# A change to a kernel

A Trainium2 kernel in raw Bass. Each change is traced through the code before it is run; then its result is given, and at the end why.

## The inputs

From the reference program:

~~~python
kernel_name = 'mk_xattn_ffn_d2_seqx_r4_e7d21c'
~~~

The reference program's inputs, by name, type and shape:

~~~text
x: float32 [4, 1024, 256]
ctx_1024: float32 [4, 154, 256]
mask_Bx1x1xS2_ik0: int32 [4, 1, 1, 154]
L0_xattn_W: float32 [256, 512]
L0_xattn_b: float32 [256]
L0_ffn_Wg: float32 [8, 256]
L0_ffn_W1: float32 [8, 512, 256]
L0_ffn_W2: float32 [8, 256, 512]
L0_ffn_W3: float32 [8, 512, 256]
L1_xattn_W_out: float32 [256, 256]
L1_ffn_w_gate: float32 [768, 256]
L1_ffn_w_up: float32 [768, 256]
L1_ffn_w_down: float32 [256, 768]
~~~

## The kernel

This version passes the check below. Parts that the changes do not touch are left out, as marked.

~~~python
from contextlib import ExitStack
import numpy as np
# ... lines 3 to 8 stand in the diff
I16 = mybir.dt.int16
U16 = mybir.dt.uint16
ALU = mybir.AluOpType
ACT = mybir.ActivationFunctionType
AX = mybir.AxisListType
P = 128
B, L, D = 4, 1024, 256
N = B * L
NT = N // P
BT = L // P
DC = D // P
S2 = 154
SR = S2 - P
E, CAP, H = 8, 512, 512
HC = H // P
CT = CAP // P
SEG = P // E
ROW = D + E
HEADS, HD = 16, 16
HI = 768
HIC = HI // P
QB = 32
EPS = 1e-5
STEP = 4
NS = NT // STEP
C_ID, C_BLK, C_TRI = 0, P, 2 * P
# ... lines 35 to 40 left out
C_ONE = C_TILE + 2 * P
# ... lines 42 to 62 left out
class Chain:
    def __init__(self, eng, sem):
        self.eng, self.sem, self.n = eng, sem, 0
    def step(self, ins):
        ins.then_inc(self.sem, 1)
        self.n += 1
    def wait(self):
        self.eng.wait_ge(self.sem, self.n)
    def link(self, ins):
        self.step(ins)
        self.wait()
# ... lines 74 to 101 left out
def build(nc, a, out, dump=None):
    with ExitStack() as ctx:
        def sem(name):
            return ctx.enter_context(nc.semaphore(name))
        def sb(stack, name, shape, dt=F32):
            return stack.enter_context(nc.sbuf_tensor(name, shape, dt))
# ... lines 108 to 113 left out
        def global_max(dve, ch, n, turned, at):
            ch.link(dve.tensor_reduce(amax[:], am[:, 0:n], AX.X, ALU.max))
            dve.wait_ge(turned, at + 1)
            ch.link(dve.tensor_reduce(am1[:], bank[3][0:1, 0:P], AX.X, ALU.max))
        def spread_max(pe, chain, turned, first):
            pe.wait_ge(chain, first)
            pe.transpose(bank[3][0:1, 0:P], amax[:], ident).then_inc(turned, 1)
            pe.wait_ge(chain, first + 1)
            pe.matmul(bank[3][:, 512:513], ones[0:1, :], am1[:], start=True, stop=True).then_inc(turned, 1)
        cst = sb(ctx, "cst", [P, C_END])
        ident = cst[:, C_ID:C_ID + P]
        ones = cst[:, C_ONE:C_ONE + P]
        x1 = sb(ctx, "x1", [P, NT, D])
        stats = sb(ctx, "stats", [P, NT, 6])
        mean = sb(ctx, "mean", [P, NT])
        rstd = sb(ctx, "rstd", [P, NT])
# ... lines 130 to 141 left out
        xr = sb(resid, "xr", [P, NT, D])
# ... lines 143 to 147 left out
        scores = sb(l0, "scores", [P, NT, E])
        with ExitStack() as st:
            wx2T = sb(st, "wx2T", [P, DC, D])
            b_bc = sb(st, "b_bc", [P, D])
            ctx_lo = sb(st, "ctx_lo", [P, B, D])
            ctx_hi = sb(st, "ctx_hi", [SR, B, D])
# ... lines 154 to 162 left out
                def _(sp):
                    sp.dma_start(cst[:], a["cst"]).then_inc(cst_in, 16)
                    for b in range(B):
                        sp.dma_start(xr[:, b * BT:(b + 1) * BT, :],
                                     tiles(a["x"])[:, b * BT:(b + 1) * BT, :]).then_inc(x_in[b], 16)
# ... lines 168 to 219 left out
                def _(pool):
                    for b in range(B):
                        pool.wait_ge(x_in[b], 16)
                        pool.wait_ge(bias_bc, b + 1)
                        t = slice(b * BT, (b + 1) * BT)
                        pool.tensor_tensor(x1[:, t, :], xr[:, t, :],
                                           bias[:, b:b + 1, :].broadcast_to([P, BT, D]), ALU.add).then_inc(x1_pre, 1)
        b_xn, b_t, b_xnT, b_mm, b_x1, b_st = (sem(n) for n in ("b_xn", "b_t", "b_xnT", "b_mm", "b_x1", "b_st"))
        b_dve, b_root, b_var = sem("b_dve"), sem("b_root"), sem("b_var")
        with nc.Block() as block:
# ... lines 230 to 252 left out
            def _(pe):
                pe.sem_inc(b_t, 2)
                def turned(s, i):
                    pe.wait_ge(b_xn, s * STEP + STEP)
                    pe.wait_ge(b_xnT, s + 1)
                    for k in range(STEP):
                        for c in range(DC):
                            mm = pe.transpose(bank[i][:, (k * DC + c) * P:(k * DC + c + 1) * P],
                                              xn[i][:, k, c * P:(c + 1) * P], ident)
                    mm.then_inc(b_t, 1)
# ... lines 263 to 285 left out
        with nc.Block() as block:
# ... lines 287 to 315 left out
            def _(pe):
                pe.sem_inc(c_t, 2)
                def turned(s, i):
                    pe.wait_ge(c_xn, s * STEP + STEP)
                    pe.wait_ge(c_xnT, s + 1)
                    for k in range(STEP):
                        for c in range(DC):
                            mm = pe.transpose(bank[i][:, (k * DC + c) * P:(k * DC + c + 1) * P],
                                              xn[i][:, k, c * P:(c + 1) * P], ident)
                    mm.then_inc(c_t, 1)
# ... lines 326 to 335 left out
            def _(act):
                act.sem_inc(c_xnT, 2)
                def copied(s, i):
                    act.wait_ge(c_t, s + 3)
                    act.copy(xnT[i][:].rearrange("p k c t -> p (k c t)"), bank[i][:, :]).then_inc(c_xnT, 1)
                act.preload_act_table(ACT.Exp)
                paired(act, NS, copied)
# ... lines 343 to 455 left out
                def _(act):
                    act.wait_ge(d_dve, 12)
                    act.activation(v[:], sg[:], ACT.Exp, bias=negmax).then_inc(d_act, 1)
# ... lines 459 to 493 left out
        with ExitStack() as st:
# ... lines 495 to 509 left out
            with nc.Block() as block:
                @block.sync
                def _(sp):
                    def weights(e, i):
                        sp.wait_ge(e_y, e + 1)
                        sp.dma_start(w1[i][:], a["w1T"][bass.ds(e, 1)].rearrange("o (c p) h -> p (o c) h", p=P)).then_inc(e_w[i], 16)
                        sp.dma_start(w3[i][:], a["w3T"][bass.ds(e, 1)].rearrange("o (c p) h -> p (o c) h", p=P)).then_inc(e_w[i], 16)
                        sp.dma_start(w2[i][:], a["w2T"][bass.ds(e, 1)].rearrange("o (c p) d -> p (o c) d", p=P)).then_inc(e_w[i], 16)
                    paired(sp, E, weights)
# ... lines 519 to 559 left out
                def _(act):
                    act.sem_inc(e_xc, 1)
                    def copied(e, i):
                        act.wait_ge(e_xT, e + 3)
                        act.copy(xgT[i][:].rearrange("p c t -> p (c t)"), bank[0][:, :]).then_inc(e_xc, 1)
# ... lines 565 to 573 left out
                def _(pe):
                    pe.sem_inc(e_xT, 2)
                    pe.sem_inc(e_y, 2)
                    def turned(e, i):
# ... lines 578 to 602 left out
        with ExitStack() as st:
# ... lines 604 to 608 left out
            f_in = [sem(f"f_in{b}") for b in range(B)]
            f_w, f_dve, f_st, f_root, f_var, f_wq, f_wt = (sem(n) for n in ("f_w", "f_dve", "f_st", "f_root", "f_var", "f_wq", "f_wt"))
            wblk = wn[:].rearrange("p (n q) -> p n q", q=QB)
            with nc.Block() as block:
                @block.sync
                def _(sp):
                    for b in range(B):
                        t = slice(b * BT, (b + 1) * BT)
                        sp.dma_start(xr[:, t, :], tiles(x2_dram)[:, t, :]).then_inc(f_in[b], 16)
                @block.scalar
                def _(act):
                    at = 0
# ... lines 621 to 628 left out
                def _(dve):
                    ch = Chain(dve, f_dve)
                    dve.wait_ge(f_w, 48)
                    ch.link(dve.tensor_reduce(wmax[:], wblk, AX.X, ALU.max, apply_absolute_value=True))
                    ch.link(dve.tensor_scalar(wmax[:], wmax[:], 1.0 / 7, 1e-12, ALU.mult, ALU.max))
                    ch.link(dve.reciprocal(winv[:], wmax[:]))
                    ch.link(dve.tensor_tensor(wi[:].rearrange("p (n q) -> p n q", q=QB), wblk,
                                              winv[:].unsqueeze(2).broadcast_to([P, NW // QB, QB]), ALU.mult))
                    dve.tensor_tensor(wblk, wi[:].rearrange("p (n q) -> p n q", q=QB),
                                      wmax[:].unsqueeze(2).broadcast_to([P, NW // QB, QB]), ALU.mult).then_inc(f_wq, 1)
                    for b in range(B):
                        dve.wait_ge(f_in[b], 16)
                        with dve.Fori(b * BT, (b + 1) * BT, 1) as t:
                            dve.bn_stats(stats[:, t, :], xr[:, t, :]).then_inc(f_st, 1)
                    dve.wait_ge(f_st, NT)
                    norm_variance(dve, ch, stats, mean[:], var[:], tmp[:])
                    dve.engine_nop().then_inc(f_var, 1)
                    dve.wait_ge(f_root, 1)
                    norm_rstd(dve, ch, root[:], var[:], rstd[:], tmp[:])
                    for i, wT in enumerate((wupT, wgateT)):
# ... lines 649 to 653 left out
                        dve.tensor_copy(wdownT[:, g * 3:g * 3 + 3, :], bank[g][:, 0:3 * D].rearrange("p (c d) -> p c d", c=3)).then_inc(f_dve, 1)
                @block.tensor
                def _(pe):
                    pe.wait_ge(f_wq, 1)
                    for i in range(2):
                        for c in range(DC):
                            for n in range(HIC):
                                w = wn[:, i * HIC * D + n * D + c * P:i * HIC * D + n * D + (c + 1) * P]
                                mm = pe.transpose(bank[i * DC + c][:, n * P:(n + 1) * P], w, ident)
                            mm.then_inc(f_wt, 1)
                    pe.wait_ge(f_dve, 18)
                    for g in range(2):
                        for c in range(3):
                            for n in range(DC):
                                at = 2 * HIC * D + n * HI + (g * 3 + c) * P
                                mm = pe.transpose(bank[g][:, c * D + n * P:c * D + (n + 1) * P], wn[:, at:at + P], ident)
                        mm.then_inc(f_wt, 1)
        if dump == 2:
            return finish(nc, out, xr, sem)
# ... lines 673 to 681 stand in the diff
            mk_lo, mk_rr, mk_hi = sb(st, "mk_lo", [P, B], I32), sb(st, "mk_rr", [RR, B], I32), sb(st, "mk_hi", [SR, B], I32)
            va_lo, va_rr, va_hi = sb(st, "va_lo", [P, B]), sb(st, "va_rr", [RR, B]), sb(st, "va_hi", [SR, B])
# ... lines 684 to 717 stand in the diff
                    sp.dma_start(ctx_lo[:], a["ctx"][:, 0:P, :].rearrange("b s d -> s b d")).then_inc(g_in, 16)
                    sp.dma_start(ctx_hi[:], a["ctx"][:, P:S2, :].rearrange("b s d -> s b d")).then_inc(g_in, 16)
                    sp.dma_start(woT[:], a["woT"].rearrange("(c p) e -> p c e", p=P)).then_inc(g_in, 16)
                    sp.dma_start(tailones[:], a["tail"]).then_inc(g_in, 16)
                    sp.dma_start(mk_lo[:], a["maskT"][0:P, :]).then_inc(g_mk, 16)
# ... lines 723 to 763 stand in the diff
                        ch.link(dve.tensor_tensor(bi[:], va[:], anyv[0:n, :], ALU.subtract))
# ... lines 765 to 962 stand in the diff
        MAGIC = 1.5 * 2.0 ** 23
        xqT = x1[:].rearrange("p t d -> p (t d)").rearrange("p (c t) -> p c t", c=DC)
        with ExitStack() as st:
            xn = [sb(st, f"hxn{i}", [P, STEP, D]) for i in range(2)]
            h_x3, h_dve, h_st, h_var, h_root, h_xn, h_am, h_pe, h_xq, h_t, h_xqT = (
                sem("h_" + n) for n in "x3 dve st var root xn am pe xq t xqT".split())
            with nc.Block() as block:
                @block.sync
                def _(sp):
                    for b in range(B):
                        t = slice(b * BT, (b + 1) * BT)
                        sp.dma_start(tiles(x3_dram)[:, t, :], xr[:, t, :]).then_inc(h_x3, 16)
                    sp.wait_ge(h_x3, 16 * B)
                @block.vector
                def _(dve):
                    ch = Chain(dve, h_dve)
                    with dve.Fori(0, NT, 1) as t:
                        dve.bn_stats(stats[:, t, :], xr[:, t, :]).then_inc(h_st, 1)
                    dve.wait_ge(h_st, NT)
                    norm_variance(dve, ch, stats, mean[:], var[:], tmp[:])
                    dve.engine_nop().then_inc(h_var, 1)
                    dve.wait_ge(h_root, 1)
                    norm_rstd(dve, ch, root[:], var[:], rstd[:], tmp[:])
                    def normed(s, i):
                        for k in range(STEP):
                            t = s * STEP + k
                            dve.tensor_scalar(xn[i][:, k, :], xr[:, t, :], mean[:, bass.ds(t, 1)], rstd[:, bass.ds(t, 1)],
                                              ALU.subtract, ALU.mult).then_inc(h_xn, 1)
                    def largest(s, i):
# ... lines 992 to 994 left out
                        dve.tensor_reduce(am[:, bass.ds(s, 1)], xn[i][:], AX.XY, ALU.max,
                                          apply_absolute_value=True).then_inc(h_am, 1)
                    dve.sem_inc(h_am, 2)
# ... lines 998 to 1002 left out
                    ch.link(dve.reciprocal(qs[:, 1:2], qs[:, 0:1]))
                    def quantized(s, i):
# ... lines 1005 to 1007 left out
                        dve.tensor_scalar(xn[i][:], xn[i][:], qs[:, 1:2], MAGIC, ALU.mult, ALU.add).then_inc(h_xq, 1)
                    paired(dve, NS, quantized)
                @block.scalar
                def _(act):
# ... lines 1012 to 1014 left out
                    act.sem_inc(h_xqT, 2)
# ... lines 1016 to 1021 left out
                def _(pe):
                    spread_max(pe, h_dve, h_pe, 13)
                    pe.sem_inc(h_t, 2)
                    def turned(s, i):
# ... lines 1026 to 1041 left out
        for stage, wT in (("up", wupT), ("gate", wgateT)):
            i_mm, i_f, i_am, i_dve, i_pe, i_q = (sem(f"{stage}_" + n) for n in "mm f am dve pe q".split())
            with nc.Block() as block:
                @block.tensor
                def _(pe):
                    pe.sem_inc(i_f, PAIRS)
# ... lines 1048 to 1057 left out
                def _(act):
                    with act.Fori(0, NB_, 1) as s:
                        for j in range(PAIRS):
                            act.wait_ge(i_mm, s * PAIRS + j + 1)
                            act.copy(fb[:, j * 2:j * 2 + 2, bass.ds(s * TB_, TB_)],
                                     bank[j][:].rearrange("p (m t) -> p m t", m=2)).then_inc(i_f, 1)
                @block.vector
                def _(dve):
                    ch = Chain(dve, i_dve)
                    with dve.Fori(0, NB_, 1) as s:
                        for j in range(PAIRS):
                            dve.wait_ge(i_f, s * PAIRS + j + 1 + PAIRS)
                            dve.tensor_reduce(am[:, bass.ds(s * PAIRS + j, 1)], fb[:, j * 2:j * 2 + 2, bass.ds(s * TB_, TB_)],
                                              AX.XY, ALU.max, apply_absolute_value=True).then_inc(i_am, 1)
# ... lines 1072 to 1074 left out
                    at = 2 if stage == "up" else 4
# ... lines 1076 to 1136 left out
                def _(act):
                    act.preload_act_table(ACT.Sigmoid)
                    def sigmoid(n, i):
                        act.wait_ge(k_gq, n + 1)
                        act.wait_ge(k_g, n + 1)
                        act.activation(sg[i], gq[i], ACT.Sigmoid, scale=qs[:, 4:5]).then_inc(k_sg, 1)
                    paired(act, NC, sigmoid)
                @block.tensor
                def _(pe):
                    spread_max(pe, k_dve, k_pe, 1)
                    spread_max(pe, k_dve, k_pe, 1 + 1 + 5 + 1)
        upst.close()
        with ExitStack() as st:
            oi = [sb(st, f"oi{i}", [P, HIC, TB_], I16) for i in range(2)]
            oq = [x1[:].rearrange("p t d -> p (t d)")[:, i * 3072:(i + 1) * 3072].rearrange("p (c t) -> p c t", c=HIC) for i in range(2)]
            x3 = [sb(st, f"x3_{i}", [P, STEP, D]) for i in range(2)]
# ... lines 1153 to 1184 left out
                def _(act):
                    act.sem_inc(m_q, 2)
                    def widened(s, i):
                        act.wait_ge(m_i, s + 1)
                        act.wait_ge(m_mm, s + 1)
                        act.copy(oq[i], oi[i][:]).then_inc(m_q, 1)
                    paired(act, NB_, widened)
# ... lines 1192 to 1208 left out
        def _(sp):
            sp.dma_start(out.rearrange("(t p) d -> p t d", p=P), buf[:]).then_inc(o, 16)
            sp.wait_ge(o, 16)
    return nc
def kernel(x, ctx_1024, mask_Bx1x1xS2_ik0, L0_xattn_W, L0_xattn_b, L0_ffn_Wg, L0_ffn_W1, L0_ffn_W2, L0_ffn_W3,
# ... lines 1214 to 1216 left out
    def turned(w):
        return np.ascontiguousarray(np.swapaxes(np.asarray(w), -1, -2))
# ... lines 1219 to 1238 left out
~~~

## The check

Each version is built for the chip and then run in the instruction-level simulator with its race detector on. The run must end, and the outputs must be finite and agree with the reference within bounds. A version can fail by a data race, a semaphore race, a deadlock, NaN or inf, wrong values, a read of memory that it has not written, or a refusal by the build. The simulator fills memory that was never written with NaN and refuses most reads of bytes that still belong to an earlier tile. The race detector takes semaphore waits and drains, with what follows from them, as order. Queue order serves between TensorE's matmuls and transposes, except in the row-tile case below; on another engine it does not order a compute instruction's write after an earlier compute instruction's read, whatever the distance. It also counts as data races, when nothing orders them, two engines on one PSUM bank and 32-partition quadrant, reads included; two matmuls from different row tiles of one tiling mode into one bank and quadrant; and two Pool instructions in which different Q7 cores both read or both write the same 16 partitions, the cores being counted from each operand's start partition. A wait on an engine's compute instruction covers its earlier compute instructions. Most reads of SBUF or PSUM bytes last written under another tensor's name are refused, padding included.

## Change 1, to the kernel above

~~~diff
--- before.py
+++ after.py
@@ -3,6 +3,7 @@
 import concourse.bass as bass
 from concourse import mybir
 F32 = mybir.dt.float32
+F32R = mybir.dt.float32r
 BF16 = mybir.dt.bfloat16
 I32 = mybir.dt.int32
 U32 = mybir.dt.uint32
@@ -673,9 +674,13 @@
         with ExitStack() as st:
             QT = 4
             QN = QT * P
+            NQ = N // QN
             G, GH = 4, 4
-            HW = 32
             RR = GH * SR
+            SW = 64
+            PR = HEADS // 2
+            MROW = 3 * HD
+            MW = 32
             woT = sb(st, "woT", [P, DC, D])
             ctx_lo = sb(st, "actx_lo", [P, B, D])
             ctx_hi = sb(st, "actx_hi", [SR, B, D])
@@ -684,34 +689,36 @@
             sc_lo, sc_rr = sb(st, "sc_lo", [P, B]), sb(st, "sc_rr", [RR, B])
             bi_lo, bi_rr, bi_hi = sb(st, "bi_lo", [P, B]), sb(st, "bi_rr", [RR, B]), sb(st, "bi_hi", [SR, B])
             anyv = sb(st, "anyv", [P, B])
-            kx_lo = sb(st, "kx_lo", [P, HEADS, HW])
-            kx_hi = sb(st, "kx_hi", [SR, HEADS, HW])
-            K = [sb(st, f"K{i}", [P, G, GH, P]) for i in range(2)]
-            Kr = [sb(st, f"Kr{i}", [P, G, GH, SR]) for i in range(2)]
+            kx = [sb(st, f"kx{n}", [n, HEADS, SW], F32R) for n in (P, SR)]
+            kxb = [sb(st, f"kxb{n}", [n, HEADS, MW], BF16) for n in (P, SR)]
+            K = [sb(st, f"K{i}", [P, PR, 2, P], F32R) for i in range(2)]
+            Kr = [sb(st, f"Kr{i}", [P, PR, RR], F32R) for i in range(2)]
             Kb = [sb(st, f"Kb{i}", [P, G, GH, S2], BF16) for i in range(2)]
-            V = [sb(st, f"V{i}", [P, HEADS, HW]) for i in range(2)]
-            Vr = [sb(st, f"Vr{i}", [RR, G, GH, HW]) for i in range(2)]
-            q = sb(st, "q", [P, QT, HEADS, HW])
-            qb = sb(st, "qb", [P, QT, HEADS, HW], BF16)
+            V = [sb(st, f"V{i}", [P, PR, 2, 2 * HD]) for i in range(2)]
+            Vr = [sb(st, f"Vr{i}", [RR, G, GH, HD]) for i in range(2)]
+            mcol = [sb(st, f"mcol{i}", [P, 4]) for i in range(2)]
+            ones2 = sb(st, "ones2", [P, 2, 2 * HD])
+            tailones = sb(st, "tailones", [RR, GH * HD])
+            q = sb(st, "q", [P, QT, HEADS, HD])
+            qb = sb(st, "qb", [P, QT, HEADS, MW], BF16)
+            qx = sb(st, "qx", [P, QT, HEADS, SW], F32R)
             qTb = sb(st, "qTb", [P, QT, G, P], BF16)
-            qT = sb(st, "qT", [P, G, QT, P])
+            qT = sb(st, "qT", [P, PR, QT, P], F32R)
             pr = [sb(st, f"pr{i}", [P, QN]) for i in range(2)]
-            o_sb = sb(st, "o_sb", [P, G, QN])
-            mcol = [sb(st, f"mcol{i}", [P, 4]) for i in range(2)]
-            rec = sb(st, "rec", [P, HEADS])
-            att = [sb(st, f"att{i}", [P, D]) for i in range(2)]
-            attT = [sb(st, f"attT{i}", [P, DC, P]) for i in range(2)]
-            tailones = sb(st, "tailones", [RR, GH * HD])
+            rec = sb(st, "rec", [P, QN])
+            attT = [sb(st, f"attT{i}", [P, QN]) for i in range(2)]
             identb = sb(st, "identb", [P, P], BF16)
-            g_in, g_dve, g_mk, g_any, g_pool = (sem(n) for n in ("g_in", "g_dve", "g_mk", "g_any", "g_pool"))
-            g_mc = sem("g_mc")
+            identr = sb(st, "identr", [P, P], F32R)
+            g_in, g_dve, g_mk, g_any, g_pool, g_set = (sem(n) for n in ("g_in", "g_dve", "g_mk", "g_any", "g_pool", "g_set"))
+            (g_q, g_qb, g_qx, g_tb, g_qTb, g_mx, g_red, g_tf, g_qTa, g_qTd, g_s, g_p, g_pv, g_n, g_pj, g_x3, g_kx, g_kt,
+             g_K, g_mc, g_done, g_go) = (sem("g_" + n) for n in (
+                "q qb qx tb qTb mx red tf qTa qTd s p pv n pj x3 kx kt K mc done go".split()))
             g_vr = [sem(f"g_vr{i}") for i in range(2)]
-            (g_kx, g_kt, g_K, g_v, g_q, g_qb, g_qTb, g_tb, g_mx, g_red, g_tf, g_qT, g_s, g_p, g_pv, g_o, g_ot, g_att,
-             g_at, g_attT, g_pj, g_x3, g_done) = (sem("g_" + n + "_n") for n in (
-                "kx kt K v q qb qTb tb mx red tf qT s p pv o ot att at attT pj x3 done".split()))
             TB, MX, SP_, OO = bank
             half = 512
             units = G * (GH + 1)
+            NKX, NKE = 12, 16
+            MAX_AT = 4
             with nc.Block() as block:
                 @block.sync
                 def _(sp):
@@ -723,41 +730,19 @@
                     sp.dma_start(mk_hi[:], a["maskT"][P:S2, :]).then_inc(g_mk, 16)
                     for h in range(GH):
                         sp.dma_start(mk_rr[h * SR:(h + 1) * SR, :], a["maskT"][P:S2, :]).then_inc(g_mk, 16)
-                    sp.wait_ge(g_pool, 14)
-                    with sp.Fori(0, B // 2, 1) as i:
-                        for b in range(2):
-                            sp.wait_ge(g_done, i * 2 + (b + 1))
-                            for h in range(GH):
-                                sp.dma_start(Vr[b][h * SR:(h + 1) * SR, :, h, 0:HD],
-                                             a["ctx"][bass.ds(i * 2 + b, 1), P:S2, :].rearrange("o s (g h d) -> (o s) g h d", g=G, h=GH)[:, :, h, :]
-                                             ).then_inc(g_vr[b], 16)
+                    sp.wait_ge(g_in, 64)
                 @block.gpsimd
                 def _(pool):
-                    def put(ins):
-                        ins.then_inc(g_pool, 1)
-                    for i in range(2):
-                        put(pool.memset(K[i][:], 0.0))
-                        put(pool.memset(Kr[i][:], 0.0))
-                        put(pool.memset(Kb[i][:], 0.0))
-                        put(pool.memset(V[i][:], 1.0))
-                        put(pool.memset(Vr[i][:], 0.0))
-                        put(pool.memset(kx_lo[:] if i == 0 else kx_hi[:], 0.0))
-                        put(pool.memset(q[:], 0.0) if i == 0 else pool.memset(qb[:], 0.0))
+                    for t in (*K, *Kr, *Kb, *V, *kx, *kxb, qx, qb, ones2):
+                        pool.memset(t[:].bitcast(F32) if t.dtype == F32R else t[:], 0.0).then_inc(g_pool, 1)
                 @block.vector
                 def _(dve):
                     ch = Chain(dve, g_dve)
-                    dve.wait_ge(g_pool, 14)
-                    ch.step(dve.memset(kx_lo[:, :, HD:HD + 1], 1.0))
-                    ch.step(dve.memset(kx_hi[:, :, HD:HD + 1], 1.0))
-                    ch.step(dve.memset(qb[:, :, :, HD + 1:HD + 2], 1.0))
-                    ch.step(dve.tensor_copy(identb[:], ident))
-                    dve.wait_ge(g_in, 64)
-                    for i in range(2):
-                        ch.step(dve.tensor_copy(Vr[i][:, :, :, HD:HW],
-                                                tailones[:].unsqueeze(1).broadcast_to([RR, G, GH * HD]).rearrange("r g (h d) -> r g h d", h=GH)))
                     dve.wait_ge(g_mk, 16 * 6)
                     for m, va in ((mk_lo, va_lo), (mk_hi, va_hi), (mk_rr, va_rr)):
                         ch.step(dve.tensor_scalar(va[:], m[:], 0.0, None, ALU.not_equal))
+                    ch.step(dve.tensor_copy(identb[:], ident))
+                    ch.step(dve.tensor_copy(identr[:], ident))
                     dve.wait_ge(g_any, 1)
                     ch.link(dve.tensor_scalar(anyv[:], TB[:, 0:B], 0.0, None, ALU.is_gt))
                     for va, bi, n in ((va_lo, bi_lo, P), (va_hi, bi_hi, SR), (va_rr, bi_rr, RR)):
@@ -765,198 +750,282 @@
                         ch.link(dve.tensor_scalar(bi[:], bi[:], 1e20, None, ALU.mult))
                     for va, s_ in ((va_lo, sc_lo), (va_rr, sc_rr)):
                         ch.link(dve.tensor_scalar(s_[:], va[:], 1.0 / 16, None, ALU.mult))
-                    dve.sem_inc(g_done, 2)
-                    def keys(b, i):
-                        dve.tensor_copy(kx_lo[:, :, 0:HD], ctx_lo[:, bass.ds(b, 1), :].rearrange("p o (h d) -> p (o h) d", d=HD)).then_inc(g_kx, 1)
-                        dve.tensor_copy(kx_hi[:, :, 0:HD], ctx_hi[:, bass.ds(b, 1), :].rearrange("p o (h d) -> p (o h) d", d=HD)).then_inc(g_kx, 1)
-                        dve.tensor_copy(kx_lo[:, :, HD + 1:HD + 2], bi_lo[:, bass.ds(b, 1)].unsqueeze(1).broadcast_to([P, HEADS, 1])).then_inc(g_kx, 1)
-                        dve.tensor_copy(kx_hi[:, :, HD + 1:HD + 2], bi_hi[:, bass.ds(b, 1)].unsqueeze(1).broadcast_to([SR, HEADS, 1])).then_inc(g_kx, 1)
-                        dve.tensor_copy(V[i][:, :, 0:HD], ctx_lo[:, bass.ds(b, 1), :].rearrange("p o (h d) -> p (o h) d", d=HD)).then_inc(g_v, 1)
+                    dve.wait_ge(g_pool, 15)
+                    for t in kx:
+                        ch.step(dve.tensor_copy(t[:, :, MROW:MROW + 1], ones[0:t.shape[0], 0:HEADS].unsqueeze(2)))
+                    ch.step(dve.memset(qb[:, :, :, HD:HD + 1], 1.0))
+                    for h in range(2):
+                        ch.step(dve.memset(ones2[:, h, h * HD:(h + 1) * HD], 1.0))
+                    ch.wait()
+                @block.tensor
+                def _(pe):
+                    pe.wait_ge(g_dve, 3)
+                    pe.matmul(TB[:, 0:B], ones, va_lo[:], start=True, stop=False)
+                    pe.matmul(TB[:, 0:B], ones[0:SR, :], va_hi[:], start=False, stop=True).then_inc(g_any, 1)
+            def blocks(eng, first, key_prep, body):
+                first()
+                with eng.Fori(0, B // 2, 1) as i:
+                    for b in range(2):
+                        bb = i * 2 + b
+                        for r in range(2):
+                            s = bb * 2 + r
+                            body(s, b, r, s + 1 if (b, r) != (1, 1) else i * -4 + 4)
+                            if r == 0:
+                                key_prep(bb + 1, 1 - b, bb + 1 if b == 0 else i * -2 + 2)
+            with nc.Block() as block:
+                @block.sync
+                def _(sp):
+                    def tails(b, i, at):
+                        sp.wait_ge(g_done, b + 1)
+                        for h in range(GH):
+                            sp.dma_start(Vr[i][h * SR:(h + 1) * SR, :, h, :],
+                                         a["ctx"][bass.ds(at, 1), P:S2, :].rearrange("o s (g h d) -> (o s) g h d", g=G, h=GH)[:, :, h, :]
+                                         ).then_inc(g_vr[i], 16)
+                    blocks(sp, lambda: tails(0, 0, 0), tails, lambda s, b, r, nx: None)
+                    sp.wait_ge(g_vr[0], 16 * GH * 3)
+                    sp.wait_ge(g_vr[1], 16 * GH * 2)
+                @block.gpsimd
+                def _(pool):
+                    def keys(b, i, at):
+                        pool.wait_ge(g_kt, b + 1)
+                        pool.wait_ge(g_done, b + 1)
+                        pool.sem_inc(g_go, 1)
+                        for n, (c, bi) in enumerate(((ctx_lo, bi_lo), (ctx_hi, bi_hi))):
+                            k = c[:, bass.ds(at, 1), :].rearrange("p o (h d) -> p (o h) d", d=HD)
+                            pool.tensor_copy(kx[n][:, :, 0:HD], k).then_inc(g_kx, 1)
+                            pool.tensor_copy(kx[n][:, :, HD:2 * HD], k).then_inc(g_kx, 1)
+                            pool.tensor_copy(kxb[n][:, :, 0:HD], k).then_inc(g_kx, 1)
+                            pool.tensor_copy(kxb[n][:, :, HD:HD + 1], bi[:, bass.ds(at, 1)].unsqueeze(1).broadcast_to([bi.shape[0], HEADS, 1])).then_inc(g_kx, 1)
+                            pool.wait_ge(g_kx, b * NKX + n * 5 + 1)
+                            pool.sem_inc(g_go, 1)
+                            pool.tensor_tensor(kx[n][:, :, 2 * HD:3 * HD], k, kx[n][:, :, 0:HD].bitcast(F32), ALU.subtract).then_inc(g_kx, 1)
+                        for h in range(2):
+                            pool.tensor_copy(V[i][:, :, h, h * HD:(h + 1) * HD],
+                                             ctx_lo[:, bass.ds(at, 1), :].rearrange("p o (n h d) -> p (o n) h d", h=2, d=HD)[:, :, h, :]).then_inc(g_kx, 1)
+                    def split(n):
+                        pool.wait_ge(g_q, n * QT + QT)
+                        pool.sem_inc(g_go, 1)
+                        pool.tensor_copy(qb[:, :, :, 0:HD], q[:]).then_inc(g_qb, 1)
+                        pool.tensor_copy(qx[:, :, :, 0:HD], q[:]).then_inc(g_qx, 1)
+                        pool.tensor_copy(qx[:, :, :, 2 * HD:3 * HD], q[:]).then_inc(g_qx, 1)
+                        pool.wait_ge(g_qx, n * 3 + 1)
+                        pool.sem_inc(g_go, 1)
+                        pool.tensor_tensor(qx[:, :, :, HD:2 * HD], q[:], qx[:, :, :, 0:HD].bitcast(F32), ALU.subtract).then_inc(g_qx, 1)
+                    def first():
+                        keys(0, 0, 0)
+                        split(0)
+                    def body(s, b, r, nx):
+                        pool.wait_ge(g_tf, s * QT + QT)
+                        split(s + 1)
+                    blocks(pool, first, keys, body)
+                @block.vector
+                def _(dve):
+                    def keys(b, i, at):
                         for n, col in enumerate((sc_lo, bi_lo, sc_rr, bi_rr)):
                             rows = P if n < 2 else RR
-                            dve.tensor_copy(mcol[i][0:rows, n:n + 1], col[:, bass.ds(b, 1)]).then_inc(g_mc, 1)
-                        dve.wait_ge(g_kt, b + 1)
+                            dve.wait_ge(g_done, b + 1)
+                            dve.tensor_copy(mcol[i][0:rows, n:n + 1], col[:, bass.ds(at, 1)]).then_inc(g_mc, 1)
+                        dve.wait_ge(g_kt, b + 2)
+                        for t, src in enumerate((TB, MX)):
+                            src = src[:].rearrange("p (n s) -> p n s", n=4)
+                            for h in range(2):
+                                rows = slice(h * SW, (h + 1) * SW)
+                                dve.tensor_copy(K[i][rows, 4 * t:4 * t + 4, h, :], src[rows, :, 0:P]).then_inc(g_K, 1)
+                                for o in range(2):
+                                    at_ = (o * 2 + h) * SR
+                                    dve.tensor_copy(Kr[i][rows, :, :].rearrange("p (t n o) r -> p t n o r", t=2, o=2)[:, t, :, o, at_:at_ + SR],
+                                                    src[rows, :, :].rearrange("p (n o) s -> p n o s", o=2)[:, :, o, P:S2]).then_inc(g_K, 1)
                         for h in range(GH):
-                            r = slice(h * HW, (h + 1) * HW)
-                            src = TB[r, :].rearrange("p (g s) -> p g s", g=G)[:, :, 0:S2]
-                            dve.tensor_copy(K[i][r, :, h, :], src[:, :, 0:P]).then_inc(g_K, 1)
-                            dve.tensor_copy(Kr[i][r, :, h, :], src[:, :, P:S2]).then_inc(g_K, 1)
-                            dve.tensor_copy(Kb[i][r, :, h, :], src).then_inc(g_K, 1)
-                    def queries(s):
-                        dve.wait_ge(g_tf, s * 2 + 1)
+                            rows = slice(h * MW, (h + 1) * MW)
+                            dve.tensor_copy(Kb[i][rows, :, h, :], SP_[rows, 0:G * S2 // 2].bitcast(BF16).rearrange("p (g s) -> p g s", g=G)).then_inc(g_K, 1)
+                    def queries(n, at):
+                        dve.wait_ge(g_qb, n + 1)
+                        dve.wait_ge(g_qx, n * 3 + 1)
                         for k in range(QT):
-                            t = s * QT + k
-                            dve.tensor_scalar(q[:, k, :, 0:HD], xr[:, bass.ds(t, 1), :].rearrange("p o (h d) -> p (o h) d", d=HD),
+                            t = at * QT + k
+                            dve.tensor_scalar(q[:, k, :, :], xr[:, bass.ds(t, 1), :].rearrange("p o (h d) -> p (o h) d", d=HD),
                                               mean[:, bass.ds(t, 1)], rstd[:, bass.ds(t, 1)], ALU.subtract, ALU.mult).then_inc(g_q, 1)
-                    def maxima(s):
+                    def maximum(n, m):
+                        dve.wait_ge(g_mx, n * 16 + m + 1)
+                        k, g = m // G, m % G
+                        dve.tensor_reduce(qx[:, k, g * GH:(g + 1) * GH, MROW].rearrange("p (u h) -> p u h", u=2),
+                                          MX[:].rearrange("p (u x) -> p u x", u=2)[:, :, 0:2 * S2].rearrange("p u (h s) -> p u h s", h=2),
+                                          AX.X, ALU.max, negate=True).then_inc(g_red, 1)
+                    def turned(n):
+                        dve.wait_ge(g_tf, n * QT + QT)
+                        dve.tensor_copy(qT[:, :, QT - 1, :], TB[:].rearrange("p (n t) -> p n t", n=PR)).then_inc(g_qTd, 1)
+                    def divided(s, h):
+                        dve.wait_ge(g_pv, s * units + (h + 1) * (units // 2) + 2)
+                        dve.reciprocal(rec[:], OO[:, half:2 * half]).then_inc(g_n, 1)
+                        dve.wait_ge(g_n, s * 4 + h * 2 + 2)
+                        dve.tensor_tensor(attT[h][:], OO[:, 0:half], rec[:], ALU.mult).then_inc(g_n, 1)
+                    def first():
+                        dve.sem_inc(g_red, 1)
+                        dve.sem_inc(g_n, 1)
+                        dve.sem_inc(g_x3, 1)
+                        dve.sem_inc(g_qb, 1)
+                        dve.sem_inc(g_qx, 1)
                         for k in range(QT):
-                            for g in range(G):
-                                for u in range(2):
-                                    n = (k * G + g) * 2 + u
-                                    dve.wait_ge(g_mx, s * 32 + n + 1)
-                                    dve.tensor_reduce(q[:, k, g * GH + u * 2:g * GH + u * 2 + 2, HD],
-                                                      MX[:, u * half:u * half + 2 * S2].rearrange("p (h s) -> p h s", h=2),
-                                                      AX.X, ALU.max, negate=True).then_inc(g_red, 1)
-                    def turned(s):
-                        for f in range(2):
-                            dve.wait_ge(g_tf, s * 2 + f + 2)
-                            dve.tensor_copy(qT[:, :, f * 2:f * 2 + 2, :], TB[:].rearrange("p (k g t) -> p g k t", k=2, g=G)).then_inc(g_qT, 1)
-                    def output(s):
-                        for k in range(QT):
-                            n = s * QT + k
-                            dve.wait_ge(g_ot, n + 1)
-                            o = OO[:, half:2 * half].rearrange("p (h w) -> p h w", w=HW)
-                            dve.reciprocal(rec[:], o[:, :, HD]).then_inc(g_att, 1)
-                            dve.wait_ge(g_att, n * 2 + 1)
-                            dve.tensor_tensor(att[k % 2][:].rearrange("p (h d) -> p h d", d=HD), o[:, :, 0:HD],
-                                              rec[:].unsqueeze(2).broadcast_to([P, HEADS, HD]), ALU.mult).then_inc(g_att, 1)
-                            dve.wait_ge(g_pj, n + 1)
-                            x = xr[:, bass.ds(n, 1), :].rearrange("p o d -> p (o d)")
-                            dve.tensor_tensor(x, x, TB[:, half:half + D], ALU.add).then_inc(g_x3, 1)
-                    dve.sem_inc(g_tf, 1)
-                    with dve.Fori(0, B // 2, 1) as i:
-                        for b in range(2):
-                            dve.wait_ge(g_done, i * 2 + (b + 1))
-                            keys(i * 2 + b, b)
-                            for r in range(2):
-                                s = (i * 2 + b) * 2 + r
-                                queries(s)
-                                maxima(s)
-                                turned(s)
-                                output(s)
+                            dve.tensor_scalar(q[:, k, :, :], xr[:, k, :].rearrange("p (h d) -> p h d", d=HD),
+                                              mean[:, k:k + 1], rstd[:, k:k + 1], ALU.subtract, ALU.mult).then_inc(g_q, 1)
+                        keys(0, 0, 0)
+                        for m in range(16):
+                            maximum(0, m)
+                        turned(0)
+                    def body(s, b, r, nx):
+                        n = s + 1
+                        dve.wait_ge(g_x3, s + 1)
+                        queries(n, nx)
+                        done = units // 2 - MAX_AT
+                        for m in range(done):
+                            maximum(n, m)
+                        divided(s, 0)
+                        for m in range(done, 16):
+                            maximum(n, m)
+                        divided(s, 1)
+                        turned(n)
+                        dve.wait_ge(g_pj, s + 1)
+                        x = xr[:, bass.ds(s * QT, QT), :]
+                        dve.tensor_tensor(x, x, OO[:].rearrange("p (k d) -> p k d", k=QT), ALU.add).then_inc(g_x3, 1)
+                    blocks(dve, first, keys, body)
                 @block.scalar
                 def _(act):
                     act.preload_act_table(ACT.Exp)
-                    def cast(s):
-                        act.wait_ge(g_q, s * QT + QT)
-                        act.copy(qb[:, :, :, 0:HD], q[:, :, :, 0:HD]).then_inc(g_qb, 1)
-                        act.wait_ge(g_tb, s + 1)
+                    def cast(n):
+                        act.wait_ge(g_tb, n + 1)
                         act.copy(qTb[:].rearrange("p k g t -> p (k g t)"), TB[:].bitcast(BF16)).then_inc(g_qTb, 1)
-                    def weights(s, b):
+                    def turned(n):
+                        for f in range(QT - 1):
+                            act.wait_ge(g_tf, n * QT + f + 1)
+                            act.copy(qT[:, :, f, :], (MX, TB)[f % 2][:].rearrange("p (n t) -> p n t", n=PR)).then_inc(g_qTa, 1)
+                    def first():
+                        act.sem_inc(g_p, 2)
+                        cast(0)
+                        turned(0)
+                    def body(s, b, r, nx):
+                        if r == 0:
+                            act.wait_ge(g_mc, s * 2 + 4)
                         for n in range(units):
-                            g, h = n // (GH + 1), n % (GH + 1)
+                            h = n % (GH + 1)
                             act.wait_ge(g_s, s * units + n + 1)
                             act.wait_ge(g_pv, s * units + n + 1)
                             rows, at = (P, 0) if h < GH else (RR, 2)
                             act.activation(pr[n % 2][0:rows, :], SP_[0:rows, (n % 2) * half:(n % 2 + 1) * half], ACT.Exp,
                                            bias=mcol[b][0:rows, at + 1:at + 2], scale=mcol[b][0:rows, at:at + 1]).then_inc(g_p, 1)
-                            if h == GH:
-                                act.wait_ge(g_pv, s * units + n + 3)
-                                act.copy(o_sb[:, g, :], OO[:, 0:half]).then_inc(g_o, 1)
-                    def back(s):
-                        for k in range(QT):
-                            n = s * QT + k
-                            act.wait_ge(g_at, n + 1)
-                            act.copy(attT[k % 2][:].rearrange("p c t -> p (c t)"), TB[:, 0:D]).then_inc(g_attT, 1)
-                    with act.Fori(0, B // 2, 1) as i:
-                        for b in range(2):
-                            act.wait_ge(g_mc, i * 8 + b * 4 + 4)
-                            for r in range(2):
-                                s = (i * 2 + b) * 2 + r
-                                cast(s)
-                                weights(s, b)
-                                back(s)
+                            if n == 1:
+                                cast(s + 1)
+                        turned(s + 1)
+                    blocks(act, first, lambda b, i, at: None, body)
                 @block.tensor
                 def _(pe):
-                    pe.wait_ge(g_dve, 9)
-                    pe.matmul(TB[:, 0:B], ones, va_lo[:], start=True, stop=False)
-                    pe.matmul(TB[:, 0:B], ones[0:SR, :], va_hi[:], start=False, stop=True).then_inc(g_any, 1)
-                    pe.sem_inc(g_pv, 2)
-                    def keys(b, i):
-                        pe.wait_ge(g_kx, b * 4 + 4)
+                    def keys(b, i, at):
+                        pe.wait_ge(g_kx, b * NKX + NKX)
+                        for n in range(PR):
+                            dst = (TB, MX)[n // 4][:].bitcast(F32R)[:, (n % 4) * 256:(n % 4) * 256 + S2]
+                            two = [t[:, 2 * n:2 * n + 2, :].rearrange("p h w -> p (h w)") for t in kx]
+                            pe.transpose(dst[:, 0:P], two[0], identr[:])
+                            pe.transpose(dst[:, P:S2], two[1], identr[0:SR, 0:SR])
                         for g in range(G):
-                            pe.transpose(TB[:, g * 256:g * 256 + P], kx_lo[:, g * GH:(g + 1) * GH, :].rearrange("p h w -> p (h w)"), ident)
-                            mm = pe.transpose(TB[:, g * 256 + P:g * 256 + S2], kx_hi[:, g * GH:(g + 1) * GH, :].rearrange("p h w -> p (h w)"),
-                                              ident[0:SR, 0:SR])
+                            dst = SP_[:, g * S2 // 2:(g + 1) * S2 // 2].bitcast(BF16)
+                            four = [t[:, g * GH:(g + 1) * GH, :].rearrange("p h w -> p (h w)") for t in kxb]
+                            pe.transpose(dst[:, 0:P], four[0], identb[:])
+                            mm = pe.transpose(dst[:, P:S2], four[1], identb[0:SR, 0:SR])
                         mm.then_inc(g_kt, 1)
-                    def scores(s, i):
-                        pe.wait_ge(g_qb, s + 1)
+                    def turn_bf16(n):
+                        pe.wait_ge(g_qb, n + 2)
                         for k in range(QT):
                             for g in range(G):
                                 mm = pe.transpose(TB[:].bitcast(BF16)[:, (k * G + g) * P:(k * G + g + 1) * P],
                                                   qb[:, k, g * GH:(g + 1) * GH, :].rearrange("p h w -> p (h w)"), identb[:])
                         mm.then_inc(g_tb, 1)
-                        pe.wait_ge(g_qTb, s + 1)
-                        for k in range(QT):
-                            for g in range(G):
-                                for u in range(2):
-                                    n = (k * G + g) * 2 + u
-                                    pe.wait_ge(g_red, s * 32 + n + 1)
-                                    pe.matmul(MX[:, u * half:u * half + 2 * S2], qTb[:, k, g, :],
-                                              Kb[i][:, g, u * 2:u * 2 + 2, :].rearrange("p h s -> p (h s)"),
-                                              start=True, stop=True).then_inc(g_mx, 1)
-                    def turned(s):
-                        pe.wait_ge(g_red, s * 32 + 34)
-                        for f in range(2):
-                            if f:
-                                pe.wait_ge(g_qT, s * 2 + 1)
-                            for k in range(2):
-                                for g in range(G):
-                                    mm = pe.transpose(TB[:, (k * G + g) * P:(k * G + g + 1) * P],
-                                                      q[:, f * 2 + k, g * GH:(g + 1) * GH, :].rearrange("p h w -> p (h w)"), ident)
+                    def maximum(n, i, m):
+                        k, g = m // G, m % G
+                        if m == 0:
+                            pe.wait_ge(g_qTb, n + 1)
+                        pe.wait_ge(g_red, n * 16 + m + 1)
+                        for u in range(2):
+                            mm = pe.matmul(MX[:, u * half:u * half + 2 * S2], qTb[:, k, g, :],
+                                           Kb[i][:, g, u * 2:u * 2 + 2, :].rearrange("p h s -> p (h s)"), start=True, stop=True)
+                        mm.then_inc(g_mx, 1)
+                    def turn(n):
+                        pe.wait_ge(g_qx, n * 3 + 4)
+                        pe.wait_ge(g_red, n * 16 + 17)
+                        for f in range(QT):
+                            if f >= 2:
+                                pe.wait_ge(g_qTa, n * 3 + f - 1)
+                            for m in range(PR):
+                                mm = pe.transpose((MX, TB)[f % 2][:].bitcast(F32R)[:, m * P:(m + 1) * P],
+                                                  qx[:, f, 2 * m:2 * m + 2, :].rearrange("p h w -> p (h w)"), identr[:])
                             mm.then_inc(g_tf, 1)
-                        pe.wait_ge(g_qT, s * 2 + 2)
-                    def attend(s, i):
+                    def first():
+                        pe.sem_inc(g_kt, 1)
+                        pe.sem_inc(g_done, 2)
+                        pe.sem_inc(g_pv, 2)
+                        keys(0, 0, 0)
+                        pe.wait_ge(g_K, NKE)
+                        turn_bf16(0)
+                        for m in range(16):
+                            maximum(0, 0, m)
+                        turn(0)
+                    def body(s, b, r, nx):
                         def score(n):
                             g, h = n // (GH + 1), n % (GH + 1)
-                            if n >= 2:
-                                pe.wait_ge(g_p, s * units + n - 1)
+                            pe.wait_ge(g_p, s * units + n + 1)
                             dst = SP_[:, (n % 2) * half:(n % 2 + 1) * half]
-                            moving = qT[:, g, :, :].rearrange("p k t -> p (k t)")
                             if h < GH:
-                                mm = pe.matmul(dst, K[i][:, g, h, :], moving, start=True, stop=True)
+                                at = g * GH + h
+                                mm = pe.matmul(dst, K[b][:, at // 2, at % 2, :], qT[:, at // 2, :, :].rearrange("p k t -> p (k t)"),
+                                               start=True, stop=True)
                             else:
-                                mm = pe.matmul(dst[0:RR, :], Kr[i][:, g, :, :].rearrange("p h s -> p (h s)"), moving, start=True, stop=True)
+                                for o in range(2):
+                                    mm = pe.matmul(dst[0:RR, :], Kr[b][:, 2 * g + o, :], qT[:, 2 * g + o, :, :].rearrange("p k t -> p (k t)"),
+                                                   start=(o == 0), stop=(o == 1))
                             mm.then_inc(g_s, 1)
                         def values(n):
                             g, h = n // (GH + 1), n % (GH + 1)
-                            pe.wait_ge(g_p, s * units + n + 1)
-                            if h == 0:
-                                pe.wait_ge(g_o, s * G + g + 1)
+                            pe.wait_ge(g_p, s * units + n + 3)
+                            if n == 0:
+                                pe.wait_ge(g_x3, s + 1)
+                            if n % (units // 2) == 0:
+                                pe.wait_ge(g_n, s * 4 + n // (units // 2) * 2 + 1)
                             if h < GH:
-                                mm = pe.matmul(OO[h * HW:(h + 1) * HW, 0:half], V[i][:, g * GH + h, :], pr[n % 2][:, :],
-                                               start=True, stop=False, skip_group_check=True)
+                                at = g * GH + h
+                                rows = slice(at % 8 // 2 * 32, at % 8 // 2 * 32 + 32)
+                                for o, w in enumerate((V[b][:, at // 2, at % 2, :], ones2[:, at % 2, :])):
+                                    mm = pe.matmul(OO[rows, o * half:(o + 1) * half], w, pr[n % 2][:, :], start=(at % 2 == 0), stop=False,
+                                                   skip_group_check=True)
                             else:
-                                mm = pe.matmul(OO[:, 0:half], Vr[i][:, g, :, :].rearrange("r h w -> r (h w)"), pr[n % 2][0:RR, :],
-                                               start=False, stop=True, skip_group_check=True)
+                                rows = slice(g % 2 * 64, g % 2 * 64 + 64)
+                                for o, w in enumerate((Vr[b][:, g, :, :].rearrange("r h d -> r (h d)"), tailones[:])):
+                                    mm = pe.matmul(OO[rows, o * half:(o + 1) * half], w, pr[n % 2][0:RR, :], start=False, stop=True,
+                                                   skip_group_check=True)
                             mm.then_inc(g_pv, 1)
+                        pe.wait_ge(g_qTa, s * 3 + 3)
+                        pe.wait_ge(g_qTd, s + 1)
                         score(0)
                         for n in range(units):
+                            if n == 1:
+                                turn_bf16(s + 1)
                             if n + 1 < units:
                                 score(n + 1)
+                            if n >= MAX_AT:
+                                maximum(s + 1, b if r == 0 else 1 - b, n - MAX_AT)
                             values(n)
-                    def project(s):
-                        pe.wait_ge(g_o, s * G + G + 1)
+                        turn(s + 1)
+                        pe.wait_ge(g_n, s * 4 + 5)
                         for k in range(QT):
-                            n = s * QT + k
-                            for g in range(G):
-                                mm = pe.transpose(OO[:, half + g * P:half + (g + 1) * P], o_sb[:, g, k * P:(k + 1) * P], ident)
-                            mm.then_inc(g_ot, 1)
-                            pe.wait_ge(g_att, n * 2 + 2)
                             for c in range(DC):
-                                mm = pe.transpose(TB[:, c * P:(c + 1) * P], att[k % 2][:, c * P:(c + 1) * P], ident)
-                            mm.then_inc(g_at, 1)
-                            pe.wait_ge(g_attT, n + 1)
-                            for c in range(DC):
-                                mm = pe.matmul(TB[:, half:half + D], attT[k % 2][:, c, :], woT[:, c, :], start=(c == 0), stop=(c == DC - 1))
-                            mm.then_inc(g_pj, 1)
-                            pe.wait_ge(g_x3, n + 1)
-                    pe.sem_inc(g_red, 2)
-                    pe.sem_inc(g_o, 1)
-                    with pe.Fori(0, B // 2, 1) as i:
-                        for b in range(2):
-                            bb = i * 2 + b
-                            keys(bb, b)
-                            pe.wait_ge(g_K, bb * 12 + 12)
-                            pe.wait_ge(g_v, bb + 1)
-                            pe.wait_ge(g_vr[b], i * 64 + 64)
-                            for r in range(2):
-                                s = bb * 2 + r
-                                scores(s, b)
-                                turned(s)
-                                attend(s, b)
-                                project(s)
+                                mm = pe.matmul(OO[:, k * D:(k + 1) * D], attT[c][:, k * P:(k + 1) * P], woT[:, c, :],
+                                               start=(c == 0), stop=(c == DC - 1))
+                        mm.then_inc(g_pj, 1)
+                        if r == 1:
                             pe.sem_inc(g_done, 1)
+                    def next_keys(b, i, at):
+                        pe.wait_ge(g_qTa, b * 6)
+                        pe.wait_ge(g_qTd, b * 2)
+                        keys(b, i, at)
+                        pe.wait_ge(g_K, b * NKE + NKE)
+                    blocks(pe, first, next_keys, body)
         if dump == 3:
             return finish(nc, out, xr, sem)
         QMAX = 32767.0
~~~

### Trace

1. The diff, in order.
- Hunk 1 adds the dtype name `F32R`.
- Hunk 2 adds `NQ`, `SW`=64, `PR`=8, `MROW`=48 and `MW`=32. `RR` stays 4*26=104.
- Hunk 3 resizes `kx`, `K`, `Kr`, `V`, `Vr`. It adds `kxb`, `qx`, `ones2`, `identr`, makes `q`/`qT` new shapes, drops `o_sb` and `att`, and renames the semaphores.
- Hunk 4 removes the `Vr` DMA loop from the setup block, waits `g_in` 64 there, and replaces the memsets by one loop of 15.
- Hunk 5 moves the loop into a second block built by `blocks`. Pool now prepares keys and splits queries, DVE copies PSUM and takes maxima, ScalarE does the exponentials, and TensorE pipelines step s with s+1. PSUM pairs `TB`, `MX`, `SP_`, `OO` are reused.

2. Setup counts. Is `g_pool` 15 reachable? `(*K, *Kr, *Kb, *V, *kx, *kxb, qx, qb, ones2)` has 2*6+3 = 15 tensors, so DVE's `wait_ge(g_pool, 15)` covers all of them. TensorE's `wait_ge(g_dve, 3)` is met by the three `va` writes, which come first. `identb`, `identr` and the mask columns are closed by `ch.wait()` and the block end.

3. Who writes `Vr` now? The old code had `pool.memset(Vr[i][:], 0.0)` and a `tailones` copy. The new list has no `Vr` in it. The only writer is `sp.dma_start(Vr[i][h * SR:(h + 1) * SR, :, h, :], ...)`. For h=0 it fills rows 0..25, column block 0; for h=3, rows 78..103, block 3. Rows 0..25 of blocks 1..3 are not written. TensorE reads `Vr[b][:, g, :, :]` whole, 104 rows by 64 columns, at unit n=4. Twelve of the sixteen blocks have no write under this name, so that read is a certain fault of its own.

4. Who waits for the `Vr` DMA? The old `pe.wait_ge(g_vr[b], i * 64 + 64)` is gone. The new waits on `g_vr` are the two at the end of `sp`. TensorE's `values(n)` waits on `g_p`, at n=0 also on `g_x3`, and at n=0 and 10 on `g_n`. ScalarE waits on `g_mc`, `g_s`, `g_pv`, `g_tb` and `g_tf`. DVE's keys wait on `g_done` and `g_kt`. No increment among these follows a DMA completion, so the DMA write of `Vr[0]` and the read at unit 4 have no path between them. The Trainium skill page on DMA says that data has landed only once the full completion increment has arrived. This is a second fault, unordered on every schedule even though the transfer is usually early.

5. Does the slot reuse of `Vr` hold? TensorE gives `g_done` 2 at the start. `tails(1)` waits 2, and `tails(2)` waits 3, reached after bb=0, r=1. That `sem_inc` follows `wait_ge(g_n, s*4+5)`, and DVE's `divided(s,1)` waited for `g_pv` s*20+22, that is, all twenty units plus the initial 2. For TensorE's reads of the slot, reuse is sound.

6. Pool `keys`: does the subtraction see its operand? It reads `kx[n][:, :, 0:HD]`, written by the first copy of each n. Each n makes four copies and one subtraction, so the wait `b * NKX + n * 5 + 1` equals 1 for n=0 and 6 for n=1. `g_kx` has no initial increment; the first copy gives 1 and the sixth instruction gives 6. Closed. The total is 2*5+2=12=`NKX`.

7. Pool `split`: the same test on `g_qx`. DVE's `first` does `dve.sem_inc(g_qx, 1)` before the four `q` writes, and Pool waits for `g_q` ≥ 4 first. So `g_qx` is already 1 when Pool enters split(0). The copies are
`pool.tensor_copy(qx[:, :, :, 0:HD], q[:]).then_inc(g_qx, 1)` → 2, then the second copy → 3. Then comes `pool.wait_ge(g_qx, n * 3 + 1)`, which asks for 1. It is met with neither copy complete. The following `tensor_tensor` reads `qx[:, :, :, 0:HD].bitcast(F32)`. At n=1 the base is 4 and the wait asks 4; at n=8 the base is 25 and the wait asks 25. The wait never covers the copy of its own split.

8. Does another wait cover it? The `sem_inc(g_go, 1)` is a sequencer increment that nothing waits on. `g_q` and `g_tf` precede the copies. DVE's pair shows the right count for a semaphore with an initial 1: reciprocal makes `g_n` s*4+h*2+2 and the wait asks for that. The Trainium skill page on GPSIMD says that consecutive Pool instructions are not a barrier between cores. Here each core reads its own 16 partitions, so a stale byte is not shown by that page. The check, however, takes waits and drains as order, and this read after write has neither.

9. Other users of `g_qx`: DVE's `queries(n)` asks n*3+1 and needs splits 0..n-1 complete, 1+3n. TensorE's `turn(n)` asks n*3+4, all of split n. Both agree.

10. Rotation over PSUM. `turn` writes `MX`, `TB`, `MX`, `TB`; f=2 waits `g_qTa` n*3+1 and f=3 waits n*3+2, so each pair is drained first. `turn_bf16(s+1)` into `TB` follows waits `g_qTa` s*3+3 and `g_qTd` s+1. `score` n waits `g_p` s*20+n+1 with initial 2, so unit n-2 has been read. `next_keys` asks `g_qTa` b*6 and `g_qTd` b*2: for b=1, six ScalarE copies and two DVE copies, the state after s=1's turn. Closed.

11. `K` counts: two sources, two halves, each one `K` and two `Kr` copies = 12, plus four `Kb` = 16 = `NKE`. Closed. No deadlock shows in the first trip: `g_kt` starts at 1, Pool's keys pass, TensorE waits 12, DVE waits `g_kt` 2.

12. Ranking. Split(0) runs before any attention unit, and its read of `qx` has no order after its writer. Later, at unit 4 of step 0, `Vr[0]` is read without a wait on its DMA and with twelve blocks never written. The first fault met is an unordered access, and the DMA fault is of the same kind; the unwritten `Vr` blocks are the close rival, should the checker let one Pool core's order stand. The forecast is a data race.

Verdict before the run: it fails with a data race (chance of passing: 2 in 100).

### Result

The version failed with a data race.

~~~text
RaceCondition: Single-core race (core 0)
READ(qx) without proper synchronization with prior op WRITE(qx) which is Pool instruction #102, but this READ is only synchronized with Pool instructions through #94.
Prior Instruction I-2635 :  PL TensorCopy out=[dt.float32r@qx_set:[[4096, 128], [64, 64], [1, 16]]] in=[dt.float32@q_set:[[1024, 128], [1, 1024]]]  update:S[g_qx]++1
Current Instruction I-2639 :  PL TensorTensor out=[dt.float32r@qx_set+16:[[4096, 128], [64, 64], [1, 16]]] in=[dt.float32@q_set:[[1024, 128], [1, 1024]], dt.float32@qx_set:[[4096, 128], [64, 64], [1, 16]]] op=AluOpType.subtract  update:S[g_qx]++1
~~~

## Trying a fix

Step 7 found it: I-2639 reads `qx` at offset 0, written by I-2635 (#102), while Pool is synchronized only through #94. `split` needs `n * 3 + 2`. Steps 3 and 4 name two more faults, mended too: `Vr` needs its zero fill and TensorE its `g_vr` wait.

~~~diff
--- before.py
+++ after.py
@@ -734,5 +734,5 @@
                 @block.gpsimd
                 def _(pool):
-                    for t in (*K, *Kr, *Kb, *V, *kx, *kxb, qx, qb, ones2):
+                    for t in (*K, *Kr, *Kb, *V, *Vr, *kx, *kxb, qx, qb, ones2):
                         pool.memset(t[:].bitcast(F32) if t.dtype == F32R else t[:], 0.0).then_inc(g_pool, 1)
                 @block.vector
@@ -751,5 +751,5 @@
                     for va, s_ in ((va_lo, sc_lo), (va_rr, sc_rr)):
                         ch.link(dve.tensor_scalar(s_[:], va[:], 1.0 / 16, None, ALU.mult))
-                    dve.wait_ge(g_pool, 15)
+                    dve.wait_ge(g_pool, 17)
                     for t in kx:
                         ch.step(dve.tensor_copy(t[:, :, MROW:MROW + 1], ones[0:t.shape[0], 0:HEADS].unsqueeze(2)))
@@ -809,5 +809,5 @@
                         pool.tensor_copy(qx[:, :, :, 0:HD], q[:]).then_inc(g_qx, 1)
                         pool.tensor_copy(qx[:, :, :, 2 * HD:3 * HD], q[:]).then_inc(g_qx, 1)
-                        pool.wait_ge(g_qx, n * 3 + 1)
+                        pool.wait_ge(g_qx, n * 3 + 2)
                         pool.sem_inc(g_go, 1)
                         pool.tensor_tensor(qx[:, :, :, HD:2 * HD], q[:], qx[:, :, :, 0:HD].bitcast(F32), ALU.subtract).then_inc(g_qx, 1)
@@ -1001,4 +1001,6 @@
                                                    skip_group_check=True)
                             mm.then_inc(g_pv, 1)
+                        if r == 0:
+                            pe.wait_ge(g_vr[b], s * 16 - b * 32 + 64)
                         pe.wait_ge(g_qTa, s * 3 + 3)
                         pe.wait_ge(g_qTd, s + 1)
~~~

The new count includes the first `qx` copy of its own split. Seventeen memsets match `g_pool` 17, and at `r == 0` the `g_vr` target is `i * 64 + 64`. The next `tails` on that buffer is issued after `g_done`, hence after this wait, so neither a semaphore race nor a deadlock should arise. The remaining counts agree on paper; the risk lies in float32r accuracy or a fault that the early stop hid. Chance of passing: 77 in 100.

The patched version passed the check.

The run confirms the patched version as a whole; it was not run on a chip. No run tested the `Vr` memsets or the `g_vr` wait alone. The `qx` count is the smallest that covers its copy. The patch cures the fault. Its `g_vr` wait is earlier than it need be: TensorE waits before `score(0)`, though `Vr` is first read in `values(4)`. A wait before that read would also serve.

## Why change 1 failed

The check takes waits and drains as the order for a read after a write, and a wait that is already met before the write adds none. Before the change no such pair stood here: ScalarE cast `q` after `act.wait_ge(g_q, s * QT + QT)`.

Whether a chip is harmed is unclear. The Trainium skill page on the GPSIMD engine shows stale bytes where a different core wrote them, and here each core reads its own share.

The trace in hindsight. Step 7 decided it, with base 4 and wait 4 at n=1, and base 25 and wait 25 at n=8.

Steps 3 and 4 named two further faults, not run to a report: 12 of 16 blocks of each `Vr` unwritten, and no wait between the `Vr` DMA and TensorE. The patched version has neither: its wait comes to 64 for i=0 and 128 for i=1 in either slot. The failing run settles step 12's doubt whether one Pool core's order would stand for the checker: it does not. Step 4's "usually early" is a guess.

To carry over. When a semaphore is given a starting increment, include it in the count of each wait that is to cover a later increment of that semaphore, the producer's wait on its own write among them. When a buffer is dropped from a memset list, or a DMA's wait from its reader, find what now covers each byte read.
